# A change to a kernel

A Trainium2 kernel in Tile for eight cores. Each change is traced through the code before it is run; then its result is given, and at the end why.

## The inputs

From the reference program:

~~~python
kernel_name = 'mk_prb_d1_jaxref_r8_47442a'
_drawn_inputs = setup_float32
def setup_float32(seed: int=0):
    np.random.seed(seed)
    _w = jnp.asarray
    def _L0_attn_setup():
        import jax, jax.numpy as jnp
        import numpy as np
        B, N, D_MODEL, H = (4, 256, 128, 16)
        key = jax.random.key(0)
        k1, k2, k3 = jax.random.split(key, 3)
        x = jax.random.normal(k1, (B, N, D_MODEL), dtype=jnp.float32)
        Wqkv = jax.random.normal(k2, (3 * D_MODEL, D_MODEL), dtype=jnp.float32) * 0.02
        bqkv = jnp.zeros((3 * D_MODEL,), dtype=jnp.float32)
        Wo = jax.random.normal(k3, (D_MODEL, D_MODEL), dtype=jnp.float32) * 0.02
        bo = jnp.zeros((D_MODEL,), dtype=jnp.float32)
        return {'x': x, 'Wqkv': Wqkv, 'bqkv': bqkv, 'Wo': Wo, 'bo': bo}
    _L0_attn_in = _L0_attn_setup()
    def _L0_ffn_setup():
        import jax, jax.numpy as jnp
        import numpy as np
        B, S, E, H, NE, TOP_K = (4, 256, 128, 256, 8, 2)
        key = jax.random.key(0)
        ks = jax.random.split(key, 5)
        s = 0.02
        return {'x': jax.random.normal(ks[0], (B, S, E), jnp.float32), 'w1': jax.random.normal(ks[1], (NE, E, H), jnp.float32) * s, 'b1': jnp.zeros((NE, H), jnp.float32), 'w2': jax.random.normal(ks[2], (NE, H, H), jnp.float32) * s, 'b2': jnp.zeros((NE, H), jnp.float32), 'w3': jax.random.normal(ks[3], (NE, H, E), jnp.float32) * s, 'b3': jnp.zeros((NE, E), jnp.float32), 'gate_w': jax.random.normal(ks[4], (E, NE), jnp.float32) * s, 'gate_b': jnp.zeros((NE,), jnp.float32)}
    _L0_ffn_in = _L0_ffn_setup()
    _d = {'L0_attn_x': _L0_attn_in['x'], 'L0_attn_Wqkv': _L0_attn_in['Wqkv'], 'L0_attn_bqkv': _L0_attn_in['bqkv'], 'L0_attn_Wo': _L0_attn_in['Wo'], 'L0_attn_bo': _L0_attn_in['bo'], 'L0_ffn_w1': _L0_ffn_in['w1'], 'L0_ffn_b1': _L0_ffn_in['b1'], 'L0_ffn_w2': _L0_ffn_in['w2'], 'L0_ffn_b2': _L0_ffn_in['b2'], 'L0_ffn_w3': _L0_ffn_in['w3'], 'L0_ffn_b3': _L0_ffn_in['b3'], 'L0_ffn_gate_w': _L0_ffn_in['gate_w'], 'L0_ffn_gate_b': _L0_ffn_in['gate_b']}
    _x0 = _d['L0_attn_x']
    _d['L0_attn_x'] = jax.random.normal(jax.random.fold_in(jax.random.key(0), 1), (16, 512, 128), dtype=_x0.dtype)
    del _x0
    return _d
def setup_float32(seed=0):
    import zlib
    import numpy as np
    out = dict(_drawn_inputs(seed))
    spreads = {'L0_attn_bqkv': (0.0, 0.357),
     'L0_attn_bo': (0.0, 0.1),
     'L0_ffn_b1': (0.0, 0.8),
     'L0_ffn_b2': (0.0, 0.8),
     'L0_ffn_b3': (0.0, 0.334),
     'L0_ffn_gate_b': (0.0, 0.474)}
    factors = {'L0_attn_Wqkv': 8.0,
     'L0_ffn_w1': 8.0,
     'L0_ffn_w2': 8.0,
     'L0_ffn_w3': 8.0,
     'L0_ffn_gate_w': 2.89}
    for name, (base, spread) in spreads.items():
        noise = np.random.default_rng([zlib.crc32(name.encode()), seed]).standard_normal(out[name].shape)
        drawn = base * np.exp(spread * noise) if base else spread * noise
        out[name] = jnp.asarray(drawn.astype(out[name].dtype))
    for name, factor in factors.items():
        out[name] = (out[name] * factor).astype(out[name].dtype)
    return out
def setup_inputs():
    return {k: jnp.asarray(v).astype(jnp.bfloat16) for k, v in setup_float32(0).items()}
~~~

## The kernel

This version passes the check below.

~~~python
import math
import struct
import concourse.bass as bass
from concourse import mybir
from concourse.kernels.custom_comms.mesh import tile_mesh_allgather_device
F32 = mybir.dt.float32
BF = mybir.dt.bfloat16
I16 = mybir.dt.int16
AF = mybir.ActivationFunctionType
OP = mybir.AluOpType
AX = mybir.AxisListType
LN2 = math.log(2.0)
ZU = 128.0 / LN2
UNIT = ZU / math.sqrt(8.0)
LIFT = 75.0
EXP_A = 0.66599
EXP_BIAS = 16256.0 + 128.0 * math.log2(EXP_A)
DEN_MIN = 1e-30
REC_MAX = 1e29
ONES2 = struct.unpack("<f", struct.pack("<I", 0x3F803F80))[0]
def input_shard_spec():
    return {"L0_attn_x": (("core_a", "core_b", "hbm"), None, None)}
def kernel(tc, ins, outs):
    nc = tc.nc
    out = outs[0]
    x = ins["L0_attn_x"]
    PS = bass.MemoryType.PSUM
    from contextlib import ExitStack
    with ExitStack() as st:
        cst = st.enter_context(tc.tile_pool(name="cst", bufs=1))
        wk = st.enter_context(tc.tile_pool(name="wk", bufs=2))
        pp = st.enter_context(tc.tile_pool(name="pp", bufs=8))
        ps = st.enter_context(tc.tile_pool(name="ps", bufs=3, space=PS))
        small = ExitStack()
        psm = small.enter_context(tc.tile_pool(name="psm", bufs=1, space=PS))
        def ct(shape, dt, name):
            return cst.tile(shape, dt, name=name)
        xs = ct([128, 8, 128], BF, "xs")
        for b in range(2):
            nc.sync.dma_start(
                out=xs[:, 4 * b : 4 * b + 4, :],
                in_=x[b].rearrange("(p t) d -> p t d", t=4),
            )
        wqkv = ct([128, 3, 128], BF, "wqkv")
        nc.scalar.dma_start(out=wqkv[:], in_=ins["L0_attn_Wqkv"].rearrange("(t p) d -> p t d", p=128))
        w1 = ct([128, 8, 256], BF, "w1")
        w2 = cst.tile([128, 8, 2, 256], BF, name="w2", tag="w2")
        w3 = ct([128, 8, 2, 128], BF, "w3")
        w1v = ins["L0_ffn_w1"].rearrange("e p h -> p e h")
        w2v = ins["L0_ffn_w2"].rearrange("e (k p) h -> p e k h", p=128)
        nc.sync.dma_start(out=w1[:, 0:2], in_=w1v[:, 0:2])
        nc.sync.dma_start(out=w2[:, 0:2], in_=w2v[:, 0:2])
        nc.sync.dma_start(out=w1[:, 2:8], in_=w1v[:, 2:8])
        for e in range(2, 8, 3):
            nc.sync.dma_start(out=w2[:, e : e + 3], in_=w2v[:, e : e + 3])
        gw = ct([128, 8], BF, "gw")
        nc.sync.dma_start(out=gw[:], in_=ins["L0_ffn_gate_w"][:])
        brow = ct([1, 384], BF, "brow")
        b12r = ct([32, 128], BF, "b12r")
        rows = ct([1, 128 + 8], BF, "rows")
        wo = ct([128, 128], BF, "wo")
        b3 = ct([8, 128], BF, "b3")
        ident = ct([128, 128], BF, "ident")
        ones = ct([128, 128], BF, "ones")
        nc.vector.memset(ones[:], 1.0)
        nc.gpsimd.affine_select(
            out=ident[:], in_=ones[:], pattern=[[1, 128]], base=0,
            channel_multiplier=-1, compare_op=OP.is_equal, fill=0.0,
        )
        nc.gpsimd.dma_start(out=brow[:], in_=ins["L0_attn_bqkv"].rearrange("(o d) -> o d", o=1))
        nc.gpsimd.dma_start(
            out=b12r[0:16, :], in_=ins["L0_ffn_b1"].rearrange("e (k p) -> (e k) p", p=128)
        )
        nc.gpsimd.dma_start(
            out=b12r[16:32, :], in_=ins["L0_ffn_b2"].rearrange("e (k p) -> (e k) p", p=128)
        )
        epsc = ct([128, 1], F32, "epsc")
        nc.vector.memset(epsc[:], 1e-5)
        warm = ct([128, 2], F32, "warm")
        nc.scalar.activation(warm[:, 0:1], epsc[:], AF.Sqrt)
        kP = ct([128, 8, 1024], BF, "kP")
        qP = ct([128, 8, 1024], BF, "qP")
        vaug = ct([128, 8, 16, 32], BF, "vaug")
        blk = ct([128, 16], F32, "blk")
        E = mybir.EngineType
        st.enter_context(tc.manual_schedule(engines={E.PE, E.Activation, E.DVE, E.SP}))
        wz = ct([128, 512], BF, "wz")
        nc.vector.memset(wz[:], 0.0)
        nc.gpsimd.memset(kP[:].rearrange("p g n -> p (g n)").bitcast(F32), ONES2)
        nc.gpsimd.memset(qP[:].rearrange("p g n -> p (g n)").bitcast(F32), 0.0)
        nc.gpsimd.memset(vaug[:].rearrange("p t h d -> p (t h d)").bitcast(F32), ONES2)
        pz = ps.tile([128, 512], F32, name="pz", tag="S")
        def warm_up(n):
            for _ in range(n):
                nc.tensor.matmul(pz[:], wz[:, 0:128], wz[:], start=True, stop=True)
        warm_up(9)
        wT = ct([128, 4, 128], BF, "wT")
        tpw = psm.tile([128, 384], BF, name="tpw", tag="F")
        for t in range(3):
            nc.tensor.transpose(tpw[:, 128 * t : 128 * t + 128], wqkv[:, t, :], ident[:])
        warm_up(4)
        st6 = wk.tile([128, 8, 6], F32, name="st6")
        mv = ct([128, 8, 2], F32, "mv")
        rstd = ct([128, 8], F32, "rstd")
        xn = ct([128, 8, 128], BF, "xn")
        for b in range(2):
            for t in range(4 * b, 4 * b + 4):
                nc.vector.bn_stats(st6[:, t, :], xs[:, t, :])
            for t in range(4 * b, 4 * b + 4):
                nc.vector.bn_aggr(mv[:, t, :], st6[:, t, :])
            sl = slice(4 * b, 4 * b + 4)
            nc.scalar.activation(rstd[:, sl], mv[:, sl, 1], AF.Sqrt, bias=epsc[:])
        nc.scalar.activation(warm[:, 1:2], epsc[:], AF.Gelu)
        for c in (1, 0):
            nc.scalar.copy(
                wT[:, c, :].rearrange("p (r d g) -> p r g d", r=2, g=8),
                tpw[:].rearrange("p (r g c d) -> p c r g d", r=2, g=8, c=3)[:, c],
            )
        for b in range(2):
            sl = slice(4 * b, 4 * b + 4)
            nc.vector.reciprocal(rstd[:, sl], rstd[:, sl])
            for t in range(4 * b, 4 * b + 4):
                nc.vector.tensor_scalar(
                    xn[:, t, :], xs[:, t, :], mv[:, t, 0:1], rstd[:, t : t + 1],
                    op0=OP.subtract, op1=OP.mult,
                )
        def trans(dst, srcs, eng, tag="A"):
            n = len(srcs)
            tp = psm.tile([128, n, 128], BF, name="tp", tag=tag)
            for j, s in enumerate(srcs):
                nc.tensor.transpose(tp[:, j, :], s, ident[:])
            if eng == "v":
                nc.vector.tensor_copy(dst, tp[:])
            else:
                nc.scalar.copy(dst, tp[:])
        xT = ct([128, 8, 128], BF, "xT")
        xnT = ct([128, 8, 128], BF, "xnT")
        bT = ct([128, 32], F32, "bT")
        trans(xnT[:, 0:4, :], [xn[:, j, :] for j in range(4)], "s")
        nc.vector.tensor_copy(
            wT[:, 2, :].rearrange("p (h d) -> p h d", d=8),
            tpw[:].rearrange("p (h c d) -> p c h d", c=3, d=8)[:, 2],
        )
        warm_up(2)
        trans(xnT[:, 4:8, :], [xn[:, 4 + j, :] for j in range(4)], "s", "F")
        trans(xT[:, 0:4, :], [xs[:, j, :] for j in range(4)], "s")
        trans(xT[:, 4:8, :], [xs[:, 4 + j, :] for j in range(4)], "s", "F")
        tpb = psm.tile([128, 32], BF, name="tpb", tag="A")
        nc.tensor.transpose(tpb[:], b12r[:], ident[0:32, 0:32])
        nc.vector.tensor_copy(bT[:], tpb[:])
        nc.gpsimd.dma_start(out=wo[:], in_=ins["L0_attn_Wo"][:])
        nc.gpsimd.dma_start(
            out=rows[:, 128:136], in_=ins["L0_ffn_gate_b"].rearrange("(o d) -> o d", o=1)
        )
        nc.gpsimd.dma_start(out=rows[:, 0:128], in_=ins["L0_attn_bo"].rearrange("(o d) -> o d", o=1))
        nc.gpsimd.dma_start(out=b3[:], in_=ins["L0_ffn_b3"][:])
        nc.gpsimd.dma_start(out=w3[:], in_=ins["L0_ffn_w3"].rearrange("e (k p) h -> p e k h", p=128))
        G = cst.tile([128, 8, 1024], BF, name="G", tag="G")
        gT = ct([8, 1024], BF, "gT")
        xall = xnT[:].rearrange("p t d -> p (t d)")
        bvc = ct([128, 1], BF, "bvc")
        rowv = ct([1, 128], BF, "rowv")
        def prologue2():
            nc.vector.tensor_reduce(
                blk[:].rearrange("p (r g) -> p r g", r=2),
                ident[:].rearrange("p (r d g) -> p r g d", r=2, g=8), axis=AX.X, op=OP.add,
            )
            bperm = ct([1, 3, 128], BF, "bperm")
            nc.vector.tensor_copy(
                bperm[:, 2, :].rearrange("o (h d) -> o h d", d=8),
                brow[:].rearrange("o (h c d) -> o c h d", c=3, d=8)[:, 2],
            )
            nc.vector.tensor_copy(
                bperm[:, 0:2].rearrange("o c (r d g) -> o c r g d", r=2, g=8)[:, 0],
                brow[:].rearrange("o (r g c d) -> o c r g d", r=2, g=8, c=3)[:, 0],
            )
            nc.vector.tensor_copy(
                bperm[:, 0:2].rearrange("o c (r d g) -> o c r g d", r=2, g=8)[:, 1],
                brow[:].rearrange("o (r g c d) -> o c r g d", r=2, g=8, c=3)[:, 1],
            )
            pbq = psm.tile([128, 3], F32, name="pbq", tag="F")
            for c in range(3):
                nc.tensor.matmul(pbq[:, c : c + 1], bperm[:, c, :], ones[0:1, 0:1], start=True, stop=True)
            bqk = ct([128, 2], F32, "bqk")
            nc.vector.tensor_copy(bqk[:], pbq[:, 0:2])
            nc.vector.tensor_copy(bvc[:], pbq[:, 2:3])
            yield
            kq = wk.tile([128, 2, 1024], BF, name="kq", tag="h2", bufs=8)
            ku, qu = kq[:, 0, :], kq[:, 1, :]
            pk = ps.tile([128, 2, 512], F32, name="pk", tag="S")
            for b in range(2):
                nc.tensor.matmul(
                    pk[:, b, :], wT[:, 1, :], xall[:, 512 * b : 512 * b + 512], start=True, stop=True
                )
            nc.vector.tensor_scalar(
                ku, pk[:].rearrange("p b n -> p (b n)"), bqk[:, 1:2], UNIT, op0=OP.add, op1=OP.mult
            )
            yield
            dk = nc.dram_tensor("dk", [128, 1024], BF)
            dq = nc.dram_tensor("dq", [128, 1024], BF)
            dc = nc.dram_tensor("dc", [16, 1024], BF)
            nc.sync.dma_start(out=dk[:, :], in_=ku)
            pk = ps.tile([128, 2, 512], F32, name="pk", tag="S")
            for b in range(2):
                nc.tensor.matmul(
                    pk[:, b, :], wT[:, 0, :], xall[:, 512 * b : 512 * b + 512], start=True, stop=True
                )
            nc.vector.tensor_scalar(
                qu, pk[:].rearrange("p b n -> p (b n)"), bqk[:, 0:1], None, op0=OP.add
            )
            nc.sync.dma_start(out=dq[:, :], in_=qu)
            for r in range(2):
                nc.sync.dma_start(
                    out=kP[64 * r + 1 : 64 * r + 9, :, :],
                    in_=dk[64 * r : 64 * r + 64, :].rearrange("(d g) n -> d g n", g=8),
                )
            for r in range(2):
                nc.sync.dma_start(
                    out=qP[64 * r + 1 : 64 * r + 9, :, :],
                    in_=dq[64 * r : 64 * r + 64, :].rearrange("(d g) n -> d g n", g=8),
                )
            yield
            trans(wT[:, 3:4, :], [wo[:]], "v", "F")
            km = wk.tile([128, 2, 2], F32, name="km")
            for b in range(2):
                bs = slice(512 * b, 512 * b + 512)
                nc.vector.tensor_reduce(km[:, b, 0:1], ku[:, bs], axis=AX.X, op=OP.max)
                nc.vector.tensor_reduce(km[:, b, 1:2], ku[:, bs], axis=AX.X, op=OP.min)
            kw = wk.tile([128, 2, 2], F32, name="kw")
            nc.vector.tensor_scalar(kw[:], km[:], 65.0 / 64.0, None, op0=OP.mult)
            nc.vector.tensor_scalar(km[:], km[:], 63.0 / 64.0, None, op0=OP.mult)
            nc.vector.tensor_tensor(kw[:, :, 0], kw[:, :, 0], km[:, :, 0], op=OP.max)
            nc.vector.tensor_tensor(kw[:, :, 1], kw[:, :, 1], km[:, :, 1], op=OP.min)
            bm = ct([128, 2, 2, 16], BF, "bm")
            for b in range(2):
                for m in range(2):
                    nc.vector.tensor_scalar(
                        bm[:, b, m, :], blk[:], kw[:, b, m : m + 1], -1.0, op0=OP.mult, op1=OP.mult
                    )
            qs = wk.tile([128, 2, 1024], BF, name="qs", tag="h2", bufs=8)
            nc.vector.tensor_scalar(qs[:, 0, :], qu, 0.0, None, op0=OP.max)
            nc.vector.tensor_scalar(qs[:, 1, :], qu, 0.0, None, op0=OP.min)
            yield
            pg = psm.tile([128, 10, 8], F32, name="pg", tag="A")
            for t in range(8):
                nc.tensor.matmul(pg[:, t, :], xT[:, t, :], gw[:], start=True, stop=True)
            nc.tensor.matmul(pg[:, 8, :], ones[:], gw[:], start=True, stop=True)
            nc.tensor.matmul(pg[:, 9, :], ones[0:1, :], rows[:, 128:136], start=True, stop=True)
            lg = ct([128, 10, 8], F32, "lg")
            nc.vector.tensor_copy(lg[:], pg[:])
            l = lg[:, 0:8, :]
            def bt_(ap):
                return ap.unsqueeze(2).to_broadcast([128, 8, 8])
            def be_(ap):
                return ap.unsqueeze(1).to_broadcast([128, 8, 8])
            tmp = ct([128, 8, 8], F32, "tmp")
            nc.gpsimd.tensor_tensor(tmp[:], bt_(mv[:, :, 0]), be_(lg[:, 8, :]), op=OP.mult)
            nc.gpsimd.tensor_tensor(l, l, tmp[:], op=OP.subtract)
            nc.gpsimd.tensor_tensor(l, l, bt_(rstd[:]), op=OP.mult)
            nc.gpsimd.tensor_tensor(l, l, be_(lg[:, 9, :]), op=OP.add)
            yield
            yield
            pr = psm.tile([1, 128], F32, name="pr", tag="F")
            nc.tensor.matmul(pr[:], bvc[:], wT[:, 3, :], start=True, stop=True)
            nc.vector.tensor_copy(rowv[:], pr[:])
            yield
            cu = ct([16, 1024], BF, "cu")
            pc = ps.tile([16, 2, 512], F32, name="pc", tag="S")
            for b in range(2):
                bs = slice(512 * b, 512 * b + 512)
                for m in range(2):
                    nc.tensor.matmul(
                        pc[:, b, :], bm[:, b, m, :], qs[:, m, bs], start=(m == 0), stop=(m == 1)
                    )
            nc.vector.tensor_scalar(
                cu[:], pc[:].rearrange("p b n -> p (b n)"), LIFT * ZU, None, op0=OP.add
            )
            nc.sync.dma_start(out=dc[:, :], in_=cu[:])
            for r in range(2):
                nc.sync.dma_start(
                    out=qP[64 * r : 64 * r + 1, :, :], in_=dc[8 * r : 8 * r + 8, :].unsqueeze(0)
                )
            yield
            for b in range(2):
                pv = psm.tile([128, 4, 128], F32, name="pv", tag="AF"[b])
                for t in range(4):
                    nc.tensor.matmul(
                        pv[:, t, :], xnT[:, 4 * b + t, :], wT[:, 2, :], start=True, stop=True
                    )
                nc.vector.tensor_copy(
                    vaug[:, 4 * b : 4 * b + 4, :, 0:8],
                    pv[:].rearrange("p t (h j) -> p t h j", j=8),
                )
            yield
            top = ct([128, 8, 8], F32, "top")
            for t in range(8):
                nc.vector.max(top[:, t, :], lg[:, t, :])
            ex = ct([128, 8, 8], F32, "ex")
            nc.gpsimd.tensor_tensor(ex[:], l, bt_(top[:, :, 0]), op=OP.subtract)
            nc.vector.tensor_tensor(tmp[:], l, bt_(top[:, :, 1]), op=OP.is_ge)
            th = ct([128, 8, 8], F32, "th")
            yield
            nc.scalar.activation(th[:], ex[:], AF.Tanh, scale=0.5)
            yield
            nc.vector.tensor_scalar(ex[:], th[:], -1.0, 1.0, op0=OP.mult, op1=OP.add)
            nc.vector.tensor_scalar(th[:], th[:], 1.0, None, op0=OP.add)
            nc.vector.reciprocal(ex[:], ex[:])
            nc.vector.tensor_tensor(ex[:], th[:], ex[:], op=OP.mult)
            sm = ct([128, 8], F32, "sm")
            nc.vector.tensor_reduce(sm[:], ex[:], axis=AX.X, op=OP.add)
            nc.vector.reciprocal(sm[:], sm[:])
            nc.vector.tensor_tensor(tmp[:], ex[:], tmp[:], op=OP.mult)
            gt = ct([128, 8, 8], BF, "gt")
            nc.vector.tensor_tensor(gt[:], tmp[:], bt_(sm[:]), op=OP.mult)
            yield
            yield
            tg = ps.tile([8, 8, 128], BF, name="tg", tag="S")
            for t in range(8):
                nc.tensor.transpose(tg[:, t, :], gt[:, t, :], ident[:])
            nc.vector.tensor_copy(gT[:].rearrange("e (t p) -> e t p", t=8), tg[:])
            gdram = nc.dram_tensor("gdram", [8, 1024], BF)
            nc.sync.dma_start(out=gdram[:, :], in_=gT[:])
            for eh in range(4):
                nc.sync.dma_start(
                    out=G[:, 2 * eh : 2 * eh + 2, :],
                    in_=gdram[2 * eh : 2 * eh + 2, :].unsqueeze(0).to_broadcast([128, 2, 1024]),
                )
            yield
        fins = []
        finS = ct([128, 8, 128], F32, "finS")
        h1s, h2s, h2gs = {}, {}, {}
        def up(e):
            h1s[e] = wk.tile([128, 2, 1024], BF, name="h1")
            for k in range(2):
                hp = ps.tile([128, 2, 512], F32, name="hp", tag="S")
                for b in range(2):
                    nc.tensor.matmul(
                        hp[:, b, :], w1[:, e, 128 * k : 128 * k + 128],
                        xall[:, 512 * b : 512 * b + 512], start=True, stop=True,
                    )
                nc.scalar.activation(
                    h1s[e][:, k, :], hp[:].rearrange("p b n -> p (b n)"), AF.Gelu,
                    bias=bT[:, 2 * e + k : 2 * e + k + 1],
                )
                yield
        def mid(e):
            h2s[e] = wk.tile([128, 2, 1024], BF, name="h2", tag="h2", bufs=8)
            for k in range(2):
                hp = ps.tile([128, 2, 512], F32, name="hp", tag="S")
                for kk in range(2):
                    for b in range(2):
                        nc.tensor.matmul(
                            hp[:, b, :], w2[:, e, kk, 128 * k : 128 * k + 128],
                            h1s[e][:, kk, 512 * b : 512 * b + 512],
                            start=(kk == 0), stop=(kk == 1),
                        )
                nc.scalar.activation(
                    h2s[e][:, k, :], hp[:].rearrange("p b n -> p (b n)"), AF.Gelu,
                    bias=bT[:, 16 + 2 * e + k : 17 + 2 * e + k],
                )
                yield
        def gate(e):
            for k in range(2):
                (nc.vector if e == 7 else nc.gpsimd).tensor_tensor(h2s[e][:, k, :], h2s[e][:, k, :], G[:, e, :], op=OP.mult)
        def start_fin(b):
            fins.append(psm.tile([128, 4, 128], F32, name="fin", tag="F"))
            fin = fins[b]
            for n, row in enumerate((rows[:, 0:128], rowv[:])):
                nc.tensor.matmul(
                    fin[:], ones[0:1, :], row.unsqueeze(1).to_broadcast([1, 4, 128]),
                    start=(n == 0), stop=False, skip_group_check=True,
                )
            for t in range(4):
                nc.tensor.matmul(
                    fin[:, t, :], gT[:, 512 * b + 128 * t : 512 * b + 128 * t + 128], b3[:],
                    start=False, stop=False, skip_group_check=True,
                )
        def down(b, e):
            for t in range(4):
                for k in range(2):
                    nc.tensor.matmul(
                        fins[b][:, t, :],
                        h2s[e][:, k, 512 * b + 128 * t : 512 * b + 128 * t + 128],
                        w3[:, e, k, :], start=False, stop=(e == 7 and k == 1),
                        skip_group_check=True,
                    )
            if e == 7:
                nc.vector.tensor_tensor(
                    finS[:, 4 * b : 4 * b + 4, :], fins[b][:], xs[:, 4 * b : 4 * b + 4, :], op=OP.add
                )
        pts = {}
        def head(i, r):
            return 8 * (r % 2) + 2 * i + r // 2
        def pair(b, i, kt, half, eng, tag):
            if tag == "pre":
                s = psm.tile([128, 2, 512], F32, name="s", tag="D")
            else:
                s = ps.tile([128, 2, 512], F32, name="s", tag="S")
            for rr in range(2):
                g = 2 * i + half
                nc.tensor.matmul(
                    s[:, rr, :],
                    kP[64 * rr : 64 * rr + 64, g, 512 * b + 128 * kt : 512 * b + 128 * kt + 128],
                    qP[64 * rr : 64 * rr + 64, g, 512 * b : 512 * b + 512],
                    start=True, stop=True,
                )
            p = pp.tile([128, 2, 512], BF, name="p", bufs=14)
            e2 = None
            if eng == "a":
                nc.scalar.activation(p[:], s[:], AF.Exp, scale=LN2 / 128.0)
            else:
                si = pp.tile([128, 2, 512], I16, name="si", bufs=2)
                w = pp.tile([128, 2, 512], I16, name="w", bufs=2)
                e2 = pp.tile([128, 2, 512], I16, name="e2", bufs=9)
                nc.vector.tensor_scalar(si[:], s[:], EXP_BIAS, 0.0, op0=OP.add, op1=OP.max)
                nc.vector.tensor_scalar(w[:], si[:], 0x7F, 0x3F00, op0=OP.bitwise_and, op1=OP.bitwise_or)
                nc.vector.tensor_tensor(p[:], si[:].bitcast(BF), w[:].bitcast(BF), op=OP.mult)
                nc.vector.tensor_scalar(e2[:], si[:], 0x7F80, None, op0=OP.bitwise_and)
                if tag == "sum":
                    nc.gpsimd.tensor_tensor(p[:], p[:], e2[:].bitcast(BF), op=OP.add)
                    e2 = None
            pts[b, i, kt, half] = (p, e2)
        avt = {}
        def av_quad(b, i, kt):
            if kt == 0:
                avt[b, i] = psm.tile([128, 512], F32, name="av", tag="A")
            av = avt[b, i]
            pt = [pts.pop((b, i, kt, half)) for half in range(2)]
            for r in range(4):
                nc.tensor.matmul(
                    av[32 * r : 32 * r + 32, :],
                    vaug[:, 4 * b + kt, head(i, r), :],
                    pt[r // 2][0][:, r % 2, :],
                    start=(kt == 0), stop=(kt == 3 and pt[r // 2][1] is None),
                    tile_position=(0, 32 * r),
                )
            for r in range(4):
                if pt[r // 2][1] is None:
                    continue
                nc.tensor.matmul(
                    av[32 * r : 32 * r + 32, :],
                    vaug[:, 4 * b + kt, head(i, r), :],
                    pt[r // 2][1][:, r % 2, :].bitcast(BF),
                    start=False, stop=(kt == 3),
                    tile_position=(0, 32 * r),
                )
        avss = {}
        def evac(b, i):
            avss[b, i] = wk.tile([128, 512], BF, name="avs", bufs=2)
            if (b, i) == (1, 3):
                nc.scalar.copy(avss[b, i][:, 0:256], avt[b, i][:, 0:256])
                nc.vector.tensor_copy(avss[b, i][:, 256:512], avt[b, i][:, 256:512])
            else:
                nc.scalar.copy(avss[b, i][:], avt[b, i][:])
        A_tok = ct([128, 8, 128], BF, "A_tok")
        AT = ct([128, 8, 128], BF, "AT")
        recs = ct([128, 2, 4, 4, 4], F32, "recs")
        def norm(b, i):
            tp = ps.tile([128, 4, 4, 32], BF, name="tpa", tag="S")
            for qt in range(4):
                nc.tensor.transpose(
                    tp[:, qt, :, :], avss[b, i][:, 128 * qt : 128 * qt + 128], ident[:]
                )
            rec = recs[:, b, i]
            nc.vector.tensor_scalar(rec, tp[:, :, :, 8], DEN_MIN, None, op0=OP.max)
            nc.vector.reciprocal(rec, rec)
            for half in range(2):
                nc.vector.tensor_tensor(
                    A_tok[:, 4 * b : 4 * b + 4, :].rearrange(
                        "p t (r i h d) -> p i h t r d", r=2, i=4, h=2
                    )[:, i, half],
                    tp[:, :, 2 * half : 2 * half + 2, 0:8],
                    rec[:, :, 2 * half : 2 * half + 2].unsqueeze(3).to_broadcast([128, 4, 2, 8]),
                    op=OP.mult,
                )
        def finish0(b):
            tp = ps.tile([128, 4, 128], BF, name="tp", tag="S")
            for t in range(4):
                nc.tensor.transpose(tp[:, t, :], A_tok[:, 4 * b + t, :], ident[:])
            if b == 1:
                nc.scalar.copy(AT[:, 4:6, :], tp[:, 0:2, :])
                nc.vector.tensor_copy(AT[:, 6:8, :], tp[:, 2:4, :])
            else:
                nc.scalar.copy(AT[:, 0:4, :], tp[:])
        mines, safe = {}, {}
        def verify(b):
            fl = wk.tile([128, 2], F32, name="fl")
            fb = wk.tile([128, 1], BF, name="fb")
            nc.vector.tensor_reduce(
                fl[:, 0:1], recs[:, b].rearrange("p i t r -> p (i t r)"), axis=AX.X, op=OP.max
            )
            nc.vector.tensor_scalar(fb[:], fl[:, 0:1], REC_MAX, None, op0=OP.is_ge)
            return fb
        def verify_all(b, fb):
            pf = ps.tile([1, 1], F32, name="pf", tag="S")
            nc.tensor.matmul(pf[:], fb[:], ones[:, 0:1], start=True, stop=True)
            safe[b] = ct([1, 1], mybir.dt.int32, f"safe{b}")
            nc.vector.tensor_copy(safe[b][:], pf[:])
        def redo(b):
            bad = nc.values_load(
                safe[b][0:1, 0:1], min_val=0, max_val=128,
                skip_runtime_bounds_check_because="it is a count of 128 zeros or ones, and only compared",
            )
            with tc.If(bad > 0):
                for r in range(2):
                    nc.vector.memset(qP[64 * r : 64 * r + 1, :, 512 * b : 512 * b + 512], 0.0)
                with tc.For_i(0, 8) as g:
                    with tc.For_i(0, 4) as t:
                        for r in range(2):
                            redo_tile(b, t, r, g)
                finish0(b)
                finish(b)
        def redo_tile(b, t, r, g):
            rs = slice(64 * r, 64 * r + 64)
            s = ps.tile([128, 512], F32, name="s", tag="S")
            kh = wk.tile([128, 1, 512], BF, name="kh", bufs=1)
            qh = wk.tile([128, 1, 128], BF, name="qh", bufs=1)
            nc.vector.tensor_copy(kh[rs], kP[rs, bass.ds(g, 1), 512 * b : 512 * b + 512])
            nc.vector.tensor_copy(qh[rs], qP[rs, bass.ds(g, 1), bass.ds(128 * t + 512 * b, 128)])
            nc.tensor.matmul(s[:], qh[rs, 0, :], kh[rs, 0, :], start=True, stop=True)
            m = wk.tile([128, 2], F32, name="m")
            nc.vector.tensor_reduce(m[:, 0:1], s[:], axis=AX.X, op=OP.max)
            nc.vector.tensor_scalar(m[:, 0:1], m[:, 0:1], -LN2 / 128.0, None, op0=OP.mult)
            p = wk.tile([128, 512], BF, name="px", bufs=1)
            nc.scalar.activation(
                p[:], s[:], AF.Exp, bias=m[:, 0:1], scale=LN2 / 128.0, accum_out=m[:, 1:2]
            )
            nc.vector.reciprocal(m[:, 1:2], m[:, 1:2])
            nc.vector.tensor_scalar(p[:], p[:], m[:, 1:2], None, op0=OP.mult)
            tp = ps.tile([128, 4, 128], BF, name="tp", tag="S")
            for kt in range(4):
                nc.tensor.transpose(tp[:, kt, :], p[:, 128 * kt : 128 * kt + 128], ident[:])
            pt = wk.tile([128, 4, 128], BF, name="pt", bufs=1)
            nc.scalar.copy(pt[:], tp[:])
            va = wk.tile([128, 4, 8], BF, name="va", bufs=1)
            nc.vector.tensor_copy(
                va[:].unsqueeze(2), vaug[:, 4 * b : 4 * b + 4, bass.ds(g + 8 * r, 1), 0:8]
            )
            a = ps.tile([128, 8], F32, name="a", tag="S")
            for kt in range(4):
                nc.tensor.matmul(a[:], pt[:, kt, :], va[:, kt, :], start=(kt == 0), stop=(kt == 3))
            nc.vector.tensor_copy(
                A_tok[:, bass.ds(t + 4 * b, 1), bass.ds(8 * g + 64 * r, 8)].rearrange("p o d -> p (o d)"), a[:]
            )
        def finish(b):
            o = ps.tile([128, 4, 128], F32, name="o", tag="S")
            for t in range(4):
                nc.tensor.matmul(
                    o[:, t, :], AT[:, 4 * b + t, :], wT[:, 3, :], start=True, stop=True
                )
            if b not in mines:
                mines[b] = ct([128, 512], BF, f"mine{b}")
            mine = mines[b]
            nc.vector.tensor_tensor(
                mine[:].rearrange("p (t d) -> p t d", t=4), o[:], finS[:, 4 * b : 4 * b + 4, :], op=OP.add
            )
        def publish(b):
            every = cst.tile([128, 8, 512], BF, name=f"every{b}", tag=["w2", "G"][b])
            mine = mines[b]
            for h in range(b + 1):
                w = 512 // (b + 1)
                dst = every[:].rearrange("p r f -> p (r f)")[:, 8 * w * h : 8 * w * h + 8 * w]
                dst = dst.rearrange("p (r f) -> p r f", r=8)
                tile_mesh_allgather_device(
                    tc, dst, mine[:, w * h : w * h + w], "R p f -> S p R f", replica_groups=[list(range(8))]
                )
                nc.sync.dma_start(
                    out=out.rearrange("(r b) (p h t) d -> b h p r (t d)", b=2, h=b + 1, t=4 // (b + 1))[b, h],
                    in_=dst,
                )
        def ffn():
            yield from up(0)
            for e in range(8):
                if e < 7:
                    yield from up(e + 1)
                yield from mid(e)
        p2 = prologue2()
        pre = [(0, 0, kt, half) for kt in range(4) for half in range(2)]
        for step, _ in enumerate(ffn()):
            next(p2, "end")
            if step == 11:
                small.close()
                psm = small.enter_context(tc.tile_pool(name="psd", bufs=1, space=PS))
            if step in (12, 15, 17, 20, 22, 25, 28, 30):
                pair(*pre.pop(0), "v", "pre")
        assert next(p2, "end") == "end"
        assert not pre
        small.close()
        psm = small.enter_context(tc.tile_pool(name="psn", bufs=1, space=PS))
        st.push(small)
        for e in range(7):
            gate(e)
        quads = [(b, i, kt) for b in range(2) for i in range(4) for kt in range(4)]
        work = quads[4:]
        todo = list(quads)
        def take():
            q = todo.pop(0)
            av_quad(*q)
            if q[2] == 3:
                evac(q[0], q[1])
        downs = {1: (0, [0, 1]), 3: (0, [2]), 5: (0, [3, 4]), 7: (0, [5]), 9: (0, [6, 7])}
        downs.update({11: (1, [0]), 13: (1, [1, 2]), 15: (1, [3]), 17: (1, [4]), 19: (1, [5]), 23: (1, [6]), 25: (1, [7])})
        for j, q in enumerate(work):
            if j == 2:
                gate(7)
            if j % 2 == 0:
                pair(*q, 0, "a", "")
                pair(*q, 1, "v", "sum" if 8 <= j < 23 else "full")
                take()
                take()
                continue
            if j == len(work) - 1:
                pair(*q, 0, "a", "")
                take()
                pair(*q, 1, "a", "")
                take()
            else:
                pair(*q, 0, "a", "")
                pair(*q, 1, "a", "")
            if j in (1, 11):
                start_fin(j // 11)
            if j % 4 == 3:
                norm(j // 16, (j // 4) % 4)
            if j == 15:
                fb = verify(0)
            elif j == 17:
                finish0(0)
                verify_all(0, fb)
            elif j == 19:
                finish(0)
            elif j == 21:
                redo(0)
                publish(0)
            if j in downs:
                for e in downs[j][1]:
                    down(downs[j][0], e)
        take()
        take()
        norm(1, 3)
        fb = verify(1)
        finish0(1)
        verify_all(1, fb)
        finish(1)
        redo(1)
        publish(1)
~~~

## The check

Each version is built for the chip and then run in the instruction-level simulator with its race detector on. The run must end, and the outputs must be finite and agree with the reference within bounds. A version can fail by a data race, a semaphore race, a deadlock, NaN or inf, wrong values, a read of memory that it has not written, or a refusal by the build. The simulator fills memory that was never written with NaN and refuses most reads of bytes that still belong to an earlier tile. Tile gives a tile its slot at its first write; tiles of one tag take their slots in the order in which the code first writes them, while other ready work may be reordered; a deadlock over slots is found when the kernel is built. The race detector takes semaphore waits and drains, with what follows from them, as order. Queue order serves between TensorE's matmuls and transposes, except in the row-tile case below; on another engine it does not order a compute instruction's write after an earlier compute instruction's read, whatever the distance. It also counts as data races, when nothing orders them, two engines on one PSUM bank and 32-partition quadrant, reads included; two matmuls from different row tiles of one tiling mode into one bank and quadrant; and two Pool instructions in which different Q7 cores both read or both write the same 16 partitions, the cores being counted from each operand's start partition. A wait on an engine's compute instruction covers its earlier compute instructions. Most reads of SBUF or PSUM bytes last written under another tensor's name are refused, padding included.

## Change 1, to the kernel above

~~~diff
--- before.py
+++ after.py
@@ -2,7 +2,6 @@
 import struct
 import concourse.bass as bass
 from concourse import mybir
-from concourse.kernels.custom_comms.mesh import tile_mesh_allgather_device
 F32 = mybir.dt.float32
 BF = mybir.dt.bfloat16
 I16 = mybir.dt.int16
@@ -15,7 +14,6 @@
 LIFT = 75.0
 EXP_A = 0.66599
 EXP_BIAS = 16256.0 + 128.0 * math.log2(EXP_A)
-DEN_MIN = 1e-30
 REC_MAX = 1e29
 ONES2 = struct.unpack("<f", struct.pack("<I", 0x3F803F80))[0]
 def input_shard_spec():
@@ -447,23 +445,18 @@
         avss = {}
         def evac(b, i):
             avss[b, i] = wk.tile([128, 512], BF, name="avs", bufs=2)
-            if (b, i) == (1, 3):
-                nc.scalar.copy(avss[b, i][:, 0:256], avt[b, i][:, 0:256])
-                nc.vector.tensor_copy(avss[b, i][:, 256:512], avt[b, i][:, 256:512])
-            else:
-                nc.scalar.copy(avss[b, i][:], avt[b, i][:])
+            nc.scalar.copy(avss[b, i][:], avt[b, i][:])
         A_tok = ct([128, 8, 128], BF, "A_tok")
         AT = ct([128, 8, 128], BF, "AT")
         recs = ct([128, 2, 4, 4, 4], F32, "recs")
         def norm(b, i):
-            tp = ps.tile([128, 4, 4, 32], BF, name="tpa", tag="S")
+            tp = psm.tile([128, 4, 4, 32], BF, name="tpa", tag="A")
             for qt in range(4):
                 nc.tensor.transpose(
                     tp[:, qt, :, :], avss[b, i][:, 128 * qt : 128 * qt + 128], ident[:]
                 )
             rec = recs[:, b, i]
-            nc.vector.tensor_scalar(rec, tp[:, :, :, 8], DEN_MIN, None, op0=OP.max)
-            nc.vector.reciprocal(rec, rec)
+            nc.vector.reciprocal(rec, tp[:, :, :, 8])
             for half in range(2):
                 nc.vector.tensor_tensor(
                     A_tok[:, 4 * b : 4 * b + 4, :].rearrange(
@@ -477,11 +470,7 @@
             tp = ps.tile([128, 4, 128], BF, name="tp", tag="S")
             for t in range(4):
                 nc.tensor.transpose(tp[:, t, :], A_tok[:, 4 * b + t, :], ident[:])
-            if b == 1:
-                nc.scalar.copy(AT[:, 4:6, :], tp[:, 0:2, :])
-                nc.vector.tensor_copy(AT[:, 6:8, :], tp[:, 2:4, :])
-            else:
-                nc.scalar.copy(AT[:, 0:4, :], tp[:])
+            nc.scalar.copy(AT[:, 4 * b : 4 * b + 4, :], tp[:])
         mines, safe = {}, {}
         def verify(b):
             fl = wk.tile([128, 2], F32, name="fl")
@@ -557,16 +546,25 @@
         def publish(b):
             every = cst.tile([128, 8, 512], BF, name=f"every{b}", tag=["w2", "G"][b])
             mine = mines[b]
-            for h in range(b + 1):
-                w = 512 // (b + 1)
-                dst = every[:].rearrange("p r f -> p (r f)")[:, 8 * w * h : 8 * w * h + 8 * w]
-                dst = dst.rearrange("p (r f) -> p r f", r=8)
-                tile_mesh_allgather_device(
-                    tc, dst, mine[:, w * h : w * h + w], "R p f -> S p R f", replica_groups=[list(range(8))]
-                )
+            n = b + 1
+            w = 512 // n
+            dst = [
+                every[:].rearrange("p r f -> p (r f)")[:, 8 * w * h : 8 * w * h + 8 * w].rearrange(
+                    "p (r f) -> p r f", r=8
+                )
+                for h in range(n)
+            ]
+            with tc.collective(replica_groups=[list(range(8))], shared_outs=dst, sems=n) as cc:
+                sems = list(cc.sems)
+                for h in range(n):
+                    cc.remote_dma_broadcast_einops(
+                        dst[h], mine[:, w * h : w * h + w], remote_sem=sems[h], repeat="R p f -> S p R f"
+                    )
+                for h in range(n):
+                    cc.wait_inc(sems[h], 16, acquire=[dst[h]])
+            for h in range(n):
                 nc.sync.dma_start(
-                    out=out.rearrange("(r b) (p h t) d -> b h p r (t d)", b=2, h=b + 1, t=4 // (b + 1))[b, h],
-                    in_=dst,
+                    out=out.rearrange("(r b) (p h t) d -> b h p r (t d)", b=2, h=n, t=4 // n)[b, h], in_=dst[h]
                 )
         def ffn():
             yield from up(0)
@@ -599,7 +597,7 @@
             if q[2] == 3:
                 evac(q[0], q[1])
         downs = {1: (0, [0, 1]), 3: (0, [2]), 5: (0, [3, 4]), 7: (0, [5]), 9: (0, [6, 7])}
-        downs.update({11: (1, [0]), 13: (1, [1, 2]), 15: (1, [3]), 17: (1, [4]), 19: (1, [5]), 23: (1, [6]), 25: (1, [7])})
+        downs.update({11 + 2 * e: (1, [e]) for e in range(8)})
         for j, q in enumerate(work):
             if j == 2:
                 gate(7)
@@ -628,12 +626,12 @@
                 verify_all(0, fb)
             elif j == 19:
                 finish(0)
-            elif j == 21:
-                redo(0)
-                publish(0)
             if j in downs:
                 for e in downs[j][1]:
                     down(downs[j][0], e)
+            if j == 21:
+                redo(0)
+                publish(0)
         take()
         take()
         norm(1, 3)
~~~

### Trace

1. The diff, hunk by hunk.
   - The `tile_mesh_allgather_device` import and `DEN_MIN` go.
   - `evac`: the ScalarE/VectorE split for (1,3) becomes one ScalarE copy of [128,512].
   - `norm`: `tpa` moves from `ps` tag "S" (3 slots) to `psm` tag "A"; the clamp of the denominator goes, and the reciprocal reads PSUM directly.
   - `finish0`: the split copy for b=1 becomes one ScalarE copy.
   - `publish`: the helper call becomes an explicit `tc.collective` with n semaphores, broadcasts, waits and stores.
   - `downs`: the second batch moves to steps 11, 13, ..., 25, one expert each.
   - `redo(0)` and `publish(0)` at j=21 now follow the downs.

2. Removed names. `DEN_MIN` was read only in `norm`, where the line is gone. The helper was called only in `publish`, also replaced. No dangling name remains.

3. `evac`. The new line is `nc.scalar.copy(avss[b, i][:], avt[b, i][:])`: PSUM fp32 in, SBUF BF out, all 512 columns. The Trainium skill's PSUM page lets ScalarE read PSUM, so the operands are legal. `avs` has 2 slots; avss(b,i) is read by its `norm` before avss(b,i+2) is written. This hunk closes.

4. `tpa` in tag "A": space. By then `psm` is the pool `psn` with `bufs=1`, since `norm` reads the reassigned variable of `kernel`. Its tags are "A" and "F". `tpa` is 4·4·32·2 = 1024 B per partition, `av` is 512·4 = 2048 B, so "A" stays one bank. `ps` keeps 3 slots of 4096 B, six banks; with A and F that makes eight. Space holds.

5. Is the single slot of "A" free each time `norm` wants it? The other user is `avt[b, i] = psm.tile([128, 512], F32, name="av", tag="A")`, first written at kt=0 and last read by `evac`. `work` has 28 entries, `todo` 32.
   - j=0: takes quads 0 and 1, (0,0,0) and (0,0,1). `av`(0,0) occupies A.
   - j=2: takes quads 2 and 3; `evac(0,0)` is the last read of `av`(0,0).
   - j=3: `norm(0,0)`; `tpa` takes A after that read.
   - j=4: takes quads 4 and 5; `av`(0,1) takes A after the VectorE reads of `tpa`.
   - j=15: `norm(0,3)`, after j=14 took quads 14 and 15 and evacuated (0,3). `av`(1,0) first appears at j=16.
   Through the ordinary trips, the slot alternates cleanly.

6. The last trip, j=27. At j=26 the takes are quads 26 and 27, (1,2,2) and (1,2,3), so `evac(1,2)` is issued. j=27 is odd and equals `len(work) - 1`, so the special branch runs: `pair`, `take()`, `pair`, `take()`. These are quads 28 and 29, (1,3,0) and (1,3,1). At kt=0 `av`(1,3) is allocated in tag "A" and first written.
   Below that branch, in the same trip, `if j % 4 == 3: norm(j // 16, (j // 4) % 4)` gives norm(1, 6 % 4) = norm(1,2). Its `tpa` now asks for tag "A", whose one slot is held by `av`(1,3).

7. Can `av`(1,3) be released first? Its remaining accessors are quads 30 and 31, the two `take()` calls after the loop, and `evac(1,3)` inside the second. Their TensorE matmuls stand in the code after the transposes of `norm(1,2)`. Could they be moved ahead? `st.enter_context(tc.manual_schedule(engines={E.PE, E.Activation, E.DVE, E.SP}))` names TensorE, ScalarE and VectorE, and those engines therefore keep the written order.
   So: the four transposes into `tpa` need A; A needs `evac(1,3)`; `evac(1,3)` needs the matmuls of (1,3,3); those are behind the transposes on TensorE. That is a cycle. Nor can `tpa` get its slot before `av`(1,3), since tiles of one tag are first written in code order and `av`(1,3) comes first there. In the earlier version `tpa` was in `ps` tag "S", so the same position was harmless.

8. The removed clamp. `nc.vector.reciprocal(rec, tp[:, :, :, 8])` reads BF from PSUM and writes F32 to SBUF; VectorE may read any dtype there, with one PSUM input. A zero denominator would give inf. Column 8 of `vaug` is one, so the denominator is the sum of the exponentials; the kernel's bound plus LIFT keeps it from vanishing for ordinary scores, and `REC_MAX` sends extreme ones to `redo`. An inf would need an extreme score, which the printed input spreads do not suggest. This is a minor exposure.

9. `finish0`. `AT[:, 4 * b : 4 * b + 4, :]` covers 4:8 for b=1, the same elements as the two halves before. The source is [128,4,128] and the shapes agree.

10. `downs`. The mapping is {11:0, 13:1, 15:2, 17:3, 19:4, 21:5, 23:6, 25:7}. `start_fin(1)` runs at j=11, above the downs in the trip, so `fins[1]` exists; its slot "F" is freed by the e=7 add of b=0 at j=9. The add for b=1 comes at j=25, before `finish(1)`. All eight experts appear once. At j=21, down(1,5) now precedes `redo(0)`, and neither writes the other's data.

11. `publish`. For b=0, n=1 and w=512; for b=1, n=2 and w=256, `dst[h]` being 2048 elements at offset 2048·h, reshaped [128,8,256]. Each broadcast names `sems[h]`, each wait is for 16 on its own semaphore with `acquire=[dst[h]]`, and the store follows. "w2" is last read by mid(7), "G" by `gate(7)`, both earlier. Whether 16 matches the broadcast's remote increment depends on the builder's collective code, which is not printed; no fault follows from the visible lines.

12. Weighing. The certain fault is the slot cycle at j=27: it rests on constants of the loop and on fixed engine order, and no data can avoid it. The clamp and the collective's count are possible at most, and would be met only in a run. The build is expected to find that `tpa` of norm(1,2) waits for `av`(1,3), whose last matmuls wait behind it on TensorE. The forecast is a deadlock.

Verdict before the run: it deadlocks (chance of passing: 4 in 100).

### Result

The version deadlocked.

~~~text
concourse.bass_interp.DeadlockException: Deadlock detected!
Tile tpa_1531 (needed by I-1532, InstMatmult from kernel.py::455) is waiting for a slot of tag 'A' of pool 'psn' (bufs=1); all of that tag's slots are held by av_1515.
If the tiles on a line above must be live at the same time, raise bufs= for their tag or give some of them another tag.
Core 0, ins I-1533, InstMatmult from kernel.py::455 deadlocked waiting for instruction I-1532, InstMatmult from kernel.py::455 to start in instruction I-1533
Core 0, ins I-1534, InstMatmult from kernel.py::455 deadlocked waiting for instruction I-1532, InstMatmult from kernel.py::455 to start in instruction I-1534
Core 0, ins I-1536, InstReciprocal from kernel.py::459 deadlocked waiting for instruction I-1533, InstMatmult from kernel.py::455 to complete in instruction I-1536
Core 0, ins I-1536, InstReciprocal from kernel.py::459 deadlocked waiting for instruction I-1535, InstMatmult from kernel.py::455 to complete in instruction I-1536
Core 0, ins I-1536, InstReciprocal from kernel.py::459 deadlocked waiting for instruction I-1534, InstMatmult 
~~~

## Trying a fix

Steps 6 and 7 found it: `tpa_1531` belongs to norm(1,2), and `av_1515`, the holder of tag 'A' in 'psn', is `av`(1,3). The repair can write `tpa` before the first `take()` of trip 27; moving `norm` above that branch keeps the new tag.

~~~diff
--- before.py
+++ after.py
@@ -608,4 +608,6 @@
                 take()
                 continue
+            if j % 4 == 3:
+                norm(j // 16, (j // 4) % 4)
             if j == len(work) - 1:
                 pair(*q, 0, "a", "")
@@ -618,6 +620,4 @@
             if j in (1, 11):
                 start_fin(j // 11)
-            if j % 4 == 3:
-                norm(j // 16, (j // 4) % 4)
             if j == 15:
                 fb = verify(0)
~~~

At j=27 slot A now goes from `av`(1,2), evacuated at j=26, to `tpa`, then to `av`(1,3). In other odd trips only `pair` and `start_fin` are passed, and neither uses A. Space is unchanged, and `verify(0)` still follows norm(0,3). The deadlock hid the run itself: the unclamped reciprocal and the explicit collective remain untested, though 16 matches eight pushes of 2. These leave a modest risk. Chance of passing: 88 in 100.

The patched version passed the check.

The run confirms the fix: with `norm` above the branch, no slot deadlock is left, and the unclamped reciprocal and the explicit collective passed in the same run, though no run tested either alone. The patched version was not run on a chip. The patch cures the fault and keeps the change whole. It reorders more than the fault asks for: in seven trips `pair` now stands behind `norm`, while the fault lay at j=27 alone. Writing `tpa` before the first `take()` of trip 27 matters only while `tpa` shares the one slot of "A": back in `ps` tag "S", as before the change, it would not wait for `av` at all.

## Why change 1 failed

The rule comes from the code, the check's description and the message: tiles of a one-slot tag are first written in code order, so a waiter must not stand ahead of the holder's last use on an engine that `manual_schedule` keeps in order. Before the change `tpa` lay in `ps` tag "S", apart from `av`, so `norm(1, 2)` could follow the first write of `av` for (1,3).

On a chip. The build stops while the instructions are being ordered, so no program exists and nothing reaches a chip.

The trace in hindsight. The forecast of a deadlock was right. Steps 6 and 7 decided it, and both hold. The result bounds step 5, whose alternation ends at the last trip, as step 6 goes on to show. The doubts on the clamp (step 8) and the collective's count (step 11) are answered only by the patched version: it has the same unclamped reciprocal and the same 16, and passed. Step 11 rested on builder code not printed; a push adds 2 per sender, so eight senders give 16. Step 8 partly guessed about scores, and the pass covers only the checked inputs.

To carry over. When a tile moves to a tag shared with other tiles, count the slots and list first writes and last reads in code order through the last loop trip, especially where that trip has its own branch.
